# A change to a kernel

A Trainium2 kernel in Tile for eight cores. Each change is traced through the code before it is run; then its result is given, and at the end why.

## The inputs

From the reference program:

~~~python
kernel_name = 'mk_xattn_ffn_d2_seqx_r4_4a5bc8'
~~~

The reference program's inputs, by name, type and shape, before any split over the cores:

~~~text
x: bfloat16 [4, 512, 256]
ctx_1024: bfloat16 [4, 64, 256]
L0_xattn_tab_g: bfloat16 [256]
L0_xattn_tab_b: bfloat16 [256]
L0_xattn_vid_g: bfloat16 [256]
L0_xattn_vid_b: bfloat16 [256]
L0_xattn_Wq: bfloat16 [256, 768]
L0_xattn_Wk: bfloat16 [256, 768]
L0_xattn_Wv: bfloat16 [256, 768]
L0_xattn_q_g: bfloat16 [768]
L0_xattn_q_b: bfloat16 [768]
L0_xattn_k_g: bfloat16 [768]
L0_xattn_k_b: bfloat16 [768]
L0_xattn_Wo: bfloat16 [768, 256]
L0_xattn_bo: bfloat16 [256]
L0_ffn_w_gate: bfloat16 [1024, 256]
L0_ffn_w_up: bfloat16 [1024, 256]
L0_ffn_w_down: bfloat16 [256, 1024]
L1_xattn_W: bfloat16 [256, 512]
L1_xattn_b: bfloat16 [256]
L1_ffn_Wr: bfloat16 [256, 8]
L1_ffn_Wg: bfloat16 [8, 256, 512]
L1_ffn_Wu: bfloat16 [8, 256, 512]
L1_ffn_Wd: bfloat16 [8, 512, 256]
L1_ffn_Sg: bfloat16 [256, 512]
L1_ffn_Su: bfloat16 [256, 512]
L1_ffn_Sd: bfloat16 [512, 256]
~~~

## The kernel

This version passes the check below.

~~~python
from concourse import mybir
from concourse.masks import make_identity
F32 = mybir.dt.float32
BF = mybir.dt.bfloat16
FH = mybir.dt.float16
ALU = mybir.AluOpType
AF = mybir.ActivationFunctionType
AX = mybir.AxisListType
ET = mybir.EngineType
EPS = 1e-5
MAGIC = 12582912.0
P = 128
def input_shard_spec():
    return {
        "x": (("core_a", "core_b"), "hbm", None),
        "ctx_1024": (("core_a", "core_b"), None, None),
    }
def kernel(tc, ins, outs):
    nc = tc.nc
    out = outs[0]
    with (
        tc.sbuf_pool(name="cst", bufs=1) as cp,
        tc.sbuf_pool(name="at", bufs=1) as ap,
        tc.sbuf_pool(name="wk", bufs=2) as wp,
        tc.sbuf_pool(name="st", bufs=4) as sp,
        tc.psum_pool(name="ps", bufs=8) as pp,
    ):
        mine = cp.tile([P, 2, 256], BF, name="mine")
        with tc.manual_schedule(engines={ET.PE, ET.Activation, ET.DVE, ET.Pool, ET.SP}):
            body(tc, ins, cp, ap, wp, sp, pp, mine)
        every = cp.tile([P, 8, 2, 256], BF, name="every", tag="big")
        with tc.collective(replica_groups=[list(range(8))], shared_outs=[every[:]], sems=1) as cc:
            (recv,) = cc.sems
            cc.remote_dma_broadcast_einops(every[:], mine[:], remote_sem=recv, repeat="R p t f -> S p R t f")
            cc.wait_inc(recv, 16, acquire=[every[:]])
        nc.sync.dma_start(out=out[:, :, :].rearrange("b s d -> (b s) d").rearrange("(r t p) f -> p r t f", t=2, p=P), in_=every[:])
def body(tc, ins, cp, ap, wp, sp, pp, mine):
    nc = tc.nc
    V, S, G, PE, sy = nc.vector, nc.scalar, nc.gpsimd, nc.tensor, nc.sync
    x, ctxd = ins["x"], ins["ctx_1024"]
    def psf():
        return pp.tile([P, 512], F32, name="b", tag="b")
    def psb():
        return pp.tile([P, 1024], BF, name="bb", tag="b")
    def psh():
        return pp.tile([P, 1024], FH, name="bh", tag="b")
    def load(name, shape, ap_, eng, dt=BF):
        t = cp.tile(shape, dt, name=name)
        eng.dma_start(out=t[:], in_=ap_)
        return t
    def s1(name, w=1, bufs=None):
        return sp.tile([P, w], F32, name=name, bufs=bufs)
    xa = load("xa", [P, 2, 256], x[0, :, :].rearrange("(t p) f -> p t f", p=P), sy)
    xt_ = [xa[:, 0, :], xa[:, 1, :]]
    ctx = load("ctx", [64, 256], ctxd[0, :, :], S)
    vecs = cp.tile([32, 128], BF, name="vecs")
    idf = cp.tile([P, P], F32, name="idf")
    make_identity(nc, idf[:])
    vrow = {}
    r0 = 0
    for nm, n, eng in (("vid_g", 2, sy), ("vid_b", 2, sy), ("tab_g", 2, S), ("tab_b", 2, S), ("k_g", 6, G), ("k_b", 6, G), ("q_g", 6, G), ("q_b", 6, G)):
        eng.dma_start(out=vecs[r0:r0 + n, :], in_=ins["L0_xattn_" + nm][:].rearrange("(c p) -> c p", p=P))
        vrow[nm] = r0
        r0 += n
    S.preload_act_table_set("natural_log_exp_and_others")
    Wk = load("Wk", [P, 2, 768], ins["L0_xattn_Wk"][:, :].rearrange("(k p) n -> p k n", p=P), sy)
    Wq = load("Wq", [P, 2, 768], ins["L0_xattn_Wq"][:, :].rearrange("(k p) n -> p k n", p=P), sy)
    wgu = cp.tile([P, 16, 256], BF, name="wgu", tag="big")
    wraw = {"g": wgu[:, 0:8, :], "u": wgu[:, 8:16, :]}
    sy.dma_start(out=wraw["g"], in_=ins["L0_ffn_w_gate"][:, :].rearrange("(c p) n -> p c n", p=P))
    sy.dma_start(out=wraw["u"], in_=ins["L0_ffn_w_up"][:, :].rearrange("(c p) n -> p c n", p=P))
    Wv = load("Wv", [P, 2, 768], ins["L0_xattn_Wv"][:, :].rearrange("(k p) n -> p k n", p=P), sy)
    wraw["d"] = load("wd", [P, 2, 1024], ins["L0_ffn_w_down"][:, :].rearrange("(c p) n -> p c n", p=P), sy)[:]
    wflat = {n: w.rearrange("p a b -> p (a b)") for n, w in wraw.items()}
    Wo = load("Wo", [P, 6, 256], ins["L0_xattn_Wo"][:, :].rearrange("(c p) n -> p c n", p=P), sy)
    bo = load("bo", [1, 256], ins["L0_xattn_bo"][:].rearrange("(o n) -> o n", o=1), G)
    b1 = load("b1", [1, 256], ins["L1_xattn_b"][:].rearrange("(o n) -> o n", o=1), G)
    Wrb = load("Wrb", [P, 2, 8], ins["L1_ffn_Wr"][:, :].rearrange("(k p) n -> p k n", p=P), G)
    W1 = load("W1", [P, 2, 512], ins["L1_xattn_W"][:, :].rearrange("(c p) n -> p c n", p=P), sy)
    Eg, Eu, Ed = [], [], []
    srcs = [(ins["L1_ffn_Sg"][:, :], ins["L1_ffn_Su"][:, :], ins["L1_ffn_Sd"][:, :])]
    srcs += [(ins["L1_ffn_Wg"][e, :, :], ins["L1_ffn_Wu"][e, :, :], ins["L1_ffn_Wd"][e, :, :]) for e in range(8)]
    for i, (va, vb, vd_) in enumerate(srcs):
        Eg.append(load(f"Eg{i}", [P, 2, 512], va.rearrange("(k p) n -> p k n", p=P), sy))
        Eu.append(load(f"Eu{i}", [P, 2, 512], vb.rearrange("(k p) n -> p k n", p=P), sy))
        Ed.append(load(f"Ed{i}", [P, 4, 256], vd_.rearrange("(k p) n -> p k n", p=P), sy))
    def const_col(name, val):
        c = cp.tile([P, 1], F32, name=name)
        V.memset(c[:], val)
        return c
    c_eps2 = const_col("c_eps2", EPS * EPS)
    c_eps = const_col("c_eps", EPS)
    c_nmag = const_col("c_nmag", -MAGIC)
    mhalf = const_col("mhalf", -0.5)
    ones = cp.tile([P, P], BF, name="ones")
    V.memset(ones[:], 1.0)
    onesf = cp.tile([P, P], F32, name="onesf")
    V.memset(onesf[:], 1.0)
    inv64 = cp.tile([64, P], BF, name="inv64")
    V.memset(inv64[:], 1.0 / 64)
    kd = ap.tile([P, 6, 2, 64], F32, name="kd")
    V.memset(kd[:], 0.0)
    vdh = ap.tile([P, 6, 2, 64], FH, name="vdh")
    V.memset(vdh[:], 0.0)
    vdl = ap.tile([P, 6, 2, 64], FH, name="vdl")
    V.memset(vdl[:], 0.0)
    ident = cp.tile([P, P], BF, name="ident")
    V.tensor_copy(out=ident[:], in_=idf[:])
    identh = cp.tile([P, P], FH, name="identh")
    V.tensor_copy(out=identh[:], in_=idf[:])
    def stats(src, n):
        st = s1("bs", 6)
        V.bn_stats(out=st[:n, :], in_=src)
        mv = s1("mv", 2)
        V.bn_aggr(out=mv[:n, :], in_=st[:n, :])
        return mv
    def rstd_act(var, n, scale, biasc):
        l = s1("lnv")
        S.activation(l[:n, :], var, AF.Ln, bias=biasc[:n, :], scale=scale)
        r = s1("rst")
        S.activation(r[:n, :], l[:n, :], AF.Exp, scale=-0.5)
        return r
    def rstd_pow(var):
        v = s1("vpe")
        V.tensor_scalar(v[:], var, EPS, None, ALU.add)
        r = s1("rsp")
        G.tensor_tensor(out=r[:], in0=v[:], in1=mhalf[:], op=ALU.pow)
        return r
    mvx = [stats(xt_[0], P)]
    rx = [rstd_act(mvx[0][:, 1:2], P, 1.0 + EPS, c_eps2)]
    mvx.append(stats(xt_[1], P))
    rx.append(rstd_act(mvx[1][:, 1:2], P, 1.0 + EPS, c_eps2))
    mvc = stats(ctx[:, :], 64)
    rc = rstd_act(mvc[:64, 1:2], 64, 1.0, c_eps)
    pv = psb()
    PE.transpose(pv[:, 0:32], vecs[:, :], ident[:32, :32])
    xp = [psf(), psf()]
    for t in range(2):
        xn = wp.tile([P, 256], F32, name="xn", tag="xc")
        V.tensor_scalar(xn[:], xt_[t], mvx[t][:, 0:1], rx[t][:], ALU.subtract, ALU.mult)
        for k in range(2):
            PE.transpose(xp[k][:, t * P:(t + 1) * P], xn[:, k * P:(k + 1) * P], idf[:])
    cn = wp.tile([64, 256], F32, name="cn", tag="q1")
    V.tensor_scalar(cn[:], ctx[:], mvc[:64, 0:1], rc[:64, :], ALU.subtract, ALU.mult)
    pc = psf()
    for k in range(2):
        PE.transpose(pc[:, k * 64:(k + 1) * 64], cn[:, k * P:(k + 1) * P], idf[:64, :64])
    vc = cp.tile([P, 32], F32, name="vc")
    V.tensor_copy(out=vc[:], in_=pv[:, 0:32])
    kgs = cp.tile([P, 12], F32, name="kgs")
    V.tensor_scalar(kgs[:], vc[:, vrow["k_g"]:vrow["k_g"] + 12], 0.125, None, ALU.mult)
    qg0, qb0 = vrow["q_g"], vrow["q_b"]
    def col(nm, k):
        return vc[:, vrow[nm] + k:vrow[nm] + k + 1]
    c32 = ap.tile([P, 2, 64], F32, name="c32")
    ch = ap.tile([P, 2, 64], FH, name="ch")
    cl = ap.tile([P, 2, 64], FH, name="cl")
    for k in range(2):
        V.tensor_scalar(c32[:, k, :], pc[:, k * 64:(k + 1) * 64], col("tab_g", k), col("tab_b", k), ALU.mult, ALU.add)
    V.tensor_copy(out=ch[:], in_=c32[:])
    V.tensor_tensor(out=cl[:], in0=c32[:], in1=ch[:], op=ALU.subtract)
    y32 = ap.tile([P, 2, 256], F32, name="y32")
    yh = ap.tile([P, 2, 256], FH, name="yh")
    yl = ap.tile([P, 2, 256], FH, name="yl")
    for k in range(2):
        V.tensor_scalar(y32[:, k, :], xp[k][:, 0:256], col("vid_g", k), col("vid_b", k), ALU.mult, ALU.add)
        S.copy(yh[:, k, :], y32[:, k, :])
    kst = sp.tile([64, 2, 6], F32, name="kst")
    kps = []
    for h in range(2):
        p = psf()
        n = 0
        for k in range(2):
            for c_ in (ch, cl):
                PE.matmul(p[:64, 0:384], lhsT=c_[:, k, :], rhs=Wk[:, k, h * 384:(h + 1) * 384], start=(n == 0), stop=(n == 3))
                n += 1
        kps.append(p)
    V.tensor_tensor(out=yl[:], in0=y32[:], in1=yh[:], op=ALU.subtract)
    wqm = s1("wqm", 2, 1)
    Wqh = ap.tile([P, 2, 768], FH, name="Wqh")
    Wql = ap.tile([P, 2, 768], FH, name="Wql")
    junk = wp.tile([P, 1024], BF, name="junk", tag="hq")
    for k in range(2):
        S.activation(junk[:, 0:768], Wq[:, k, :], AF.Copy, scale=1.0 / 768, accum_out=wqm[:, k:k + 1])
    def wq_split(k):
        V.tensor_scalar(Wqh[:, k, :], Wq[:, k, :], wqm[:, k:k + 1], None, ALU.subtract)
        V.scalar_tensor_tensor(out=Wql[:, k, :], in0=Wq[:, k, :], scalar=wqm[:, k:k + 1], in1=Wqh[:, k, :], op0=ALU.subtract, op1=ALU.subtract)
    wq_split(0)
    qps = [psf() for _ in range(3)]
    def q_mm(k):
        for c in range(6):
            for n, (w_, y_) in enumerate(((Wqh, yh), (Wqh, yl), (Wql, yh))):
                PE.matmul(qps[c // 2][:, (c % 2) * 256:(c % 2) * 256 + 256], lhsT=w_[:, k, c * P:(c + 1) * P], rhs=y_[:, k, :], start=(k == 0 and n == 0 and c % 2 == 0), stop=(k == 1 and n == 2 and c % 2 == 1))
    for h in range(2):
        V.bn_stats(out=kst[:, h, :], in_=kps[h][:64, 0:384])
    kmv = sp.tile([64, 2], F32, name="kmv")
    V.bn_aggr(out=kmv[:], in_=kst[:].rearrange("p a b -> p (a b)"))
    rk = rstd_act(kmv[:, 1:2], 64, 1.0, c_eps)
    wq_split(1)
    asum = [s1(f"asum{i}", bufs=1) for i in range(3)]
    jw = wp.tile([P, 2048], BF, name="jw", tag="tb")
    S.activation(jw[:], wflat["g"], AF.Abs, accum_out=asum[0][:])
    kn = wp.tile([64, 768], F32, name="kn", tag="w4")
    for h in range(2):
        V.tensor_scalar(kn[:, h * 384:(h + 1) * 384], kps[h][:64, 0:384], kmv[:, 0:1], rk[:64, :], ALU.subtract, ALU.mult)
    q_mm(0)
    pk = psf()
    for c in range(6):
        PE.transpose(pk[:, c * 64:(c + 1) * 64], kn[:, c * P:(c + 1) * P], idf[:64, :64])
    q_mm(1)
    kT = wp.tile([P, 6, 64], F32, name="kT", tag="kT", bufs=1)
    V.tensor_tensor(out=kT[:], in0=pk[:, 0:384].rearrange("p (c j) -> p c j", c=6), in1=kgs[:, 0:6].unsqueeze(2).broadcast_to([P, 6, 64]), op=ALU.mult)
    V.tensor_tensor(out=kT[:], in0=kT[:], in1=kgs[:, 6:12].unsqueeze(2).broadcast_to([P, 6, 64]), op=ALU.add)
    for h in range(2):
        ps_ = slice(h * 64, (h + 1) * 64)
        V.tensor_tensor(out=kd[ps_, :, h, :], in0=kT[ps_, :, :], in1=vc[ps_, qg0:qg0 + 6].unsqueeze(2).broadcast_to([64, 6, 64]), op=ALU.mult)
    pvv = psf()
    for c in range(6):
        n = 0
        for k in range(2):
            for c_ in (ch, cl):
                PE.matmul(pvv[:, c * 64:(c + 1) * 64], lhsT=Wv[:, k, c * P:(c + 1) * P], rhs=c_[:, k, :], start=(n == 0), stop=(n == 3))
                n += 1
    qT = ap.tile([P, 6, 256], F32, name="qTa")
    qs = ap.tile([P, 6, 256], F32, name="qs")
    for i in range(3):
        sl = slice(i * 2, i * 2 + 2)
        S.copy(qT[:, sl, :], qps[i][:].rearrange("p (a b) -> p a b", a=2))
        S.activation(qs[:, sl, :], qps[i][:].rearrange("p (a b) -> p a b", a=2), AF.Square)
    v32 = ap.tile([P, 6, 64], F32, name="v32")
    S.copy(v32[:].rearrange("p c j -> p (c j)"), pvv[:, 0:384])
    for h in range(2):
        ps_ = slice(h * 64, (h + 1) * 64)
        G.tensor_copy(out=vdh[ps_, :, h, :], in_=v32[ps_, :, :])
        G.tensor_tensor(out=vdl[ps_, :, h, :], in0=v32[ps_, :, :], in1=vdh[ps_, :, h, :], op=ALU.subtract)
    Cb = ap.tile([P, 768], F32, name="Cb")
    pcb = [psf(), psf()]
    for c in range(6):
        for g_ in range(2):
            ps_ = slice(g_ * 64, (g_ + 1) * 64)
            PE.matmul(pcb[g_][:, c * 64:(c + 1) * 64], lhsT=vc[ps_, qb0 + c:qb0 + c + 1].broadcast_to([64, P]), rhs=kT[ps_, c, :], start=True, stop=True)
    for g_ in range(2):
        S.copy(Cb[:].rearrange("p (c g j) -> p c g j", c=6, g=2)[:, :, g_, :], pcb[g_][:, 0:384].rearrange("p (c j) -> p c j", c=6))
    rq = []
    for t in range(2):
        pq = psf()
        for c in range(6):
            PE.matmul(pq[:, 0:1], lhsT=qs[:, c, t * P:(t + 1) * P], rhs=onesf[:, 0:1], start=(c == 0), stop=(c == 5))
        rq.append(rstd_act(pq[:, 0:1], P, 1.0 / 768, c_eps))
    mw = [s1(f"mw{i}", bufs=1) for i in range(3)]
    rw = [s1(f"rw{i}", bufs=1) for i in range(3)]
    mw127 = s1("mw127", 3, 1)
    def wmean(i):
        pm = psf()
        PE.matmul(pm[:, 0:1], lhsT=onesf[:], rhs=asum[i][:], start=True, stop=True)
        V.tensor_scalar(mw[i][:], pm[:, 0:1], 1.0 / 262144, 1e-5, ALU.mult, ALU.max)
        V.reciprocal(out=rw[i][:], in_=mw[i][:])
        V.tensor_scalar(mw127[:, i:i + 1], mw[i][:], 1.0 / 127, None, ALU.mult)
    tbs = {}
    def tern(i, n):
        tb = wp.tile([P, 2048], BF, name="tb")
        for q in range(2):
            ta = wp.tile([P, 1024], F32, name="ta", bufs=1)
            G.tensor_scalar(ta[:], wflat[n][:, q * 1024:(q + 1) * 1024], rw[i][:], MAGIC, ALU.mult, ALU.add)
            S.activation(tb[:, q * 1024:(q + 1) * 1024], ta[:], AF.Sign, bias=c_nmag[:])
        tbs[n] = tb
    WT = {"d": cp.tile([P, 8, 256], BF, name="wTd"), "g": cp.tile([P, 2, 1024], BF, name="wTg"), "u": cp.tile([P, 2, 1024], BF, name="wTu")}
    def tern_T(n, q, eng):
        tb = tbs[n]
        p = psb()
        if n == "d":
            for i in range(4):
                for k in range(2):
                    c = q * 4 + i
                    PE.transpose(p[:, i * 256 + k * P:i * 256 + (k + 1) * P], tb[:, k * 1024 + c * P:k * 1024 + (c + 1) * P], ident[:])
            o = WT[n][:, q * 4:(q + 1) * 4, :].rearrange("p a b -> p (a b)")
        else:
            for c in range(8):
                PE.transpose(p[:, c * P:(c + 1) * P], tb[:, c * 256 + q * P:c * 256 + (q + 1) * P], ident[:])
            o = WT[n][:, q, :]
        if eng is V:
            V.tensor_copy(out=o, in_=p[:])
        else:
            S.copy(o, p[:])
    sims, mxs = [None, None], [None, None]
    def sim_mm(t):
        sim = wp.tile([P, 768], F32, name="sim", tag="w4")
        sims[t] = sim
        for h in range(2):
            p = psf()
            for i in range(3):
                c = h * 3 + i
                PE.matmul(p[:, i * P:(i + 1) * P], lhsT=qT[:, c, t * P:(t + 1) * P], rhs=kd[:, c, :, :].rearrange("p a b -> p (a b)"), start=True, stop=True)
            V.scalar_tensor_tensor(out=sim[:, h * 384:(h + 1) * 384], in0=p[:, 0:384], scalar=rq[t][:], in1=Cb[:, h * 384:(h + 1) * 384], op0=ALU.mult, op1=ALU.add)
    def h12(t):
        return sims[t][:].rearrange("p (h j) -> p h j", h=12)
    def sm_max(t):
        mx = s1("mx", 12)
        V.tensor_reduce(out=mx[:], in_=h12(t), axis=AX.X, op=ALU.max)
        V.tensor_tensor(out=h12(t), in0=h12(t), in1=mx[:].unsqueeze(2).broadcast_to([P, 12, 64]), op=ALU.subtract)
        S.activation(sims[t][:], sims[t][:], AF.Exp)
    def sm_norm(t):
        sm = s1("sm", 12)
        V.tensor_reduce(out=sm[:], in_=h12(t), axis=AX.X, op=ALU.add)
        rs = s1("rs", 12)
        V.reciprocal(out=rs[:], in_=sm[:])
        V.tensor_tensor(out=h12(t), in0=h12(t), in1=rs[:].unsqueeze(2).broadcast_to([P, 12, 64]), op=ALU.mult)
    VW = ap.tile([P, 6, 256], F32, name="VW")
    def vw():
        for cc in range(3):
            p = psf()
            for i in range(2):
                c = cc * 2 + i
                for n, v_ in enumerate((vdh, vdl)):
                    PE.matmul(p[:, i * 256:(i + 1) * 256], lhsT=v_[:, c, :, :].rearrange("p a b -> p (a b)"), rhs=Wo[:, c, :], start=(n == 0), stop=(n == 1))
            S.copy(VW[:, cc * 2:cc * 2 + 2, :], p[:].rearrange("p (a b) -> p a b", a=2))
    x1p = [None, None]
    def attn_out(t):
        AT = wp.tile([P, 768], F32, name="AT")
        for h in range(2):
            p = psf()
            for i in range(3):
                c = h * 3 + i
                PE.transpose(p[:, i * P:(i + 1) * P], sims[t][:, c * P:(c + 1) * P], idf[:])
            S.copy(AT[:, h * 384:(h + 1) * 384], p[:, 0:384])
        po = psf()
        PE.matmul(po[:, 0:256], lhsT=ident[:], rhs=xt_[t], start=True, stop=False)
        PE.matmul(po[:, 0:256], lhsT=ones[0:1, :], rhs=bo[:, :], start=False, stop=False)
        for c in range(6):
            PE.matmul(po[:, 0:256], lhsT=AT[:, c * P:(c + 1) * P], rhs=VW[:, c, :], start=False, stop=(c == 5))
        x1 = wp.tile([P, 256], F32, name="x1")
        S.copy(x1[:], po[:, 0:256])
        x1p[t] = x1
    F = [dict(), dict()]
    def f1(t):
        d, x1 = F[t], x1p[t]
        mv = stats(x1[:], P)
        r = rstd_pow(mv[:, 1:2])
        xc = wp.tile([P, 256], F32, name="xc")
        V.tensor_scalar(xc[:], x1[:], mv[:, 0:1], None, ALU.subtract)
        am = s1("am")
        V.tensor_reduce(out=am[:], in_=xc[:], axis=AX.X, op=ALU.max, apply_absolute_value=True)
        a = s1("a_")
        V.tensor_scalar(a[:], am[:], r[:], 1e-5, ALU.mult, ALU.max)
        ra = s1("ra")
        V.reciprocal(out=ra[:], in_=a[:])
        f = s1("f_")
        V.tensor_scalar(f[:], ra[:], r[:], 127.0, ALU.mult, ALU.mult)
        q1 = wp.tile([P, 256], F32, name="q1")
        V.tensor_scalar(q1[:], xc[:], f[:], MAGIC, ALU.mult, ALU.add)
        qq = wp.tile([P, 256], BF, name="qq")
        V.tensor_scalar(qq[:], q1[:], MAGIC, 127.0, ALU.subtract, ALU.min)
        sg = s1("sg", 2)
        V.tensor_scalar(sg[:], mw127[:, 0:2], a[:], None, ALU.mult)
        d["sg"] = sg
        p = psb()
        for k in range(2):
            PE.transpose(p[:, k * P:(k + 1) * P], qq[:, k * P:(k + 1) * P], ident[:])
        qTt = wp.tile([P, 256], BF, name="qT")
        S.copy(qTt[:], p[:, 0:256])
        d["qT"] = qTt
    def f2(t):
        d = F[t]
        hh = wp.tile([P, 1024], F32, name="hh", tag="w4")
        ah2 = s1("ah2", 2)
        d["hh"], d["ah2"] = hh, ah2
        sg = d["sg"]
        for h in range(2):
            pg, pu = psf(), psf()
            hs = slice(h * 512, (h + 1) * 512)
            for k in range(2):
                PE.matmul(pg[:], lhsT=d["qT"][:, k * P:(k + 1) * P], rhs=WT["g"][:, k, hs], start=(k == 0), stop=(k == 1))
            for k in range(2):
                PE.matmul(pu[:], lhsT=d["qT"][:, k * P:(k + 1) * P], rhs=WT["u"][:, k, hs], start=(k == 0), stop=(k == 1))
            gs = wp.tile([P, 512], F32, name="gs", tag="AT")
            S.activation(gs[:], pg[:], AF.Silu, scale=sg[:, 0:1])
            V.tensor_tensor(out=hh[:, hs], in0=gs[:], in1=pu[:], op=ALU.mult)
            V.tensor_reduce(out=ah2[:, h:h + 1], in_=hh[:, hs], axis=AX.X, op=ALU.max, apply_absolute_value=True)
    def f3(t):
        d = F[t]
        hh, ah2, sg = d["hh"], d["ah2"], d["sg"]
        ah = s1("ah")
        V.tensor_tensor(out=ah[:], in0=ah2[:, 0:1], in1=ah2[:, 1:2], op=ALU.max)
        V.tensor_scalar(ah[:], ah[:], sg[:, 1:2], 1e-5, ALU.mult, ALU.max)
        rh = s1("rh")
        V.reciprocal(out=rh[:], in_=ah[:])
        f2_ = s1("f2")
        V.tensor_scalar(f2_[:], rh[:], sg[:, 1:2], 127.0, ALU.mult, ALU.mult)
        sd = s1("sd")
        hq = wp.tile([P, 1024], BF, name="hq")
        hT = wp.tile([P, 1024], BF, name="hT")
        p = psb()
        for h in range(2):
            hs = slice(h * 512, (h + 1) * 512)
            V.tensor_scalar(hh[:, hs], hh[:, hs], f2_[:], MAGIC, ALU.mult, ALU.add)
            V.tensor_scalar(hq[:, hs], hh[:, hs], MAGIC, 127.0, ALU.subtract, ALU.min)
            for c in range(h * 4, h * 4 + 4):
                PE.transpose(p[:, c * P:(c + 1) * P], hq[:, c * P:(c + 1) * P], ident[:])
            S.copy(hT[:, hs], p[:, hs])
        V.tensor_scalar(sd[:], ah[:], mw127[:, 2:3], None, ALU.mult)
        d["hT"], d["sd"] = hT, sd
    def f4(t):
        d = F[t]
        pd = psf()
        for c in range(8):
            PE.matmul(pd[:, 0:256], lhsT=d["hT"][:, c * P:(c + 1) * P], rhs=WT["d"][:, c, :], start=(c == 0), stop=(c == 7))
        x2 = wp.tile([P, 256], F32, name="x2")
        V.scalar_tensor_tensor(out=x2[:], in0=pd[:, 0:256], scalar=d["sd"][:], in1=x1p[t][:], op0=ALU.mult, op1=ALU.add)
        d["x2"] = x2
    W1T = cp.tile([P, 2, 256], FH, name="W1T")
    W2T = cp.tile([P, 2, 256], BF, name="W2T")
    cst1 = cp.tile([P, 256], F32, name="cst1")
    Wr = cp.tile([P, 2, 8], F32, name="Wr")
    def w1_prep():
        w1m = s1("w1m", 2, 1)
        V.tensor_reduce(out=w1m[:], in_=W1[:, :, 0:256], axis=AX.X, op=ALU.add)
        V.tensor_scalar(w1m[:], w1m[:], 1.0 / 256, None, ALU.mult)
        W1c = cp.tile([P, 2, 256], FH, name="W1c")
        for e in range(2):
            V.tensor_scalar(W1c[:, e, :], W1[:, e, 0:256], w1m[:, e:e + 1], None, ALU.subtract)
        p1, p2 = psh(), psb()
        for k in range(2):
            for e in range(2):
                PE.transpose(p1[:, k * 256 + e * P:k * 256 + (e + 1) * P], W1c[:, e, k * P:(k + 1) * P], identh[:])
                PE.transpose(p2[:, k * 256 + e * P:k * 256 + (e + 1) * P], W1[:, e, 256 + k * P:256 + (k + 1) * P], ident[:])
        S.copy(W1T[:].rearrange("p a b -> p (a b)"), p1[:, 0:512])
        S.copy(W2T[:].rearrange("p a b -> p (a b)"), p2[:, 0:512])
        pcs = psf()
        for k in range(2):
            PE.matmul(pcs[:, k * P:(k + 1) * P], lhsT=ctx[:, k * P:(k + 1) * P], rhs=inv64[:, :], start=True, stop=True)
        cm = cp.tile([P, 2, P], FH, name="cm")
        S.copy(cm[:].rearrange("p a b -> p (a b)"), pcs[:, 0:256])
        pb = psf()
        PE.matmul(pb[:, 0:256], lhsT=ones[0:1, :], rhs=b1[:, :], start=True, stop=False)
        for k in range(2):
            PE.matmul(pb[:, 0:256], lhsT=cm[:, k, :], rhs=W2T[:, k, :], start=False, stop=(k == 1))
        S.copy(cst1[:], pb[:, 0:256])
        G.tensor_copy(out=Wr[:], in_=Wrb[:])
    def l1(t):
        d = F[t]
        x2 = d["x2"]
        x2b = wp.tile([P, 256], FH, name="x2b")
        S.copy(x2b[:], x2[:])
        mv = stats(x2[:], P)
        r = rstd_pow(mv[:, 1:2])
        x2c = wp.tile([P, 256], F32, name="x2c", tag="q1")
        G.tensor_tensor(out=x2c[:], in0=x2[:], in1=cst1[:], op=ALU.add)
        p = psh()
        for k in range(2):
            PE.transpose(p[:, k * P:(k + 1) * P], x2b[:, k * P:(k + 1) * P], identh[:])
        x2T = wp.tile([P, 256], FH, name="x2T")
        S.copy(x2T[:], p[:, 0:256])
        pl = psf()
        for k in range(2):
            PE.matmul(pl[:, 0:256], lhsT=x2T[:, k * P:(k + 1) * P], rhs=W1T[:, k, :], start=(k == 0), stop=(k == 1))
        x3 = wp.tile([P, 256], F32, name="x3")
        V.scalar_tensor_tensor(out=x3[:], in0=pl[:, 0:256], scalar=r[:], in1=x2c[:], op0=ALU.mult, op1=ALU.add)
        d["x3"] = x3
    def router_a(t):
        d = F[t]
        x3 = d["x3"]
        mv = stats(x3[:], P)
        r = rstd_pow(mv[:, 1:2])
        xm = wp.tile([P, 256], F32, name="xm", tag="xc")
        V.tensor_scalar(xm[:], x3[:], mv[:, 0:1], r[:], ALU.subtract, ALU.mult)
        p = psf()
        for k in range(2):
            PE.transpose(p[:, k * P:(k + 1) * P], xm[:, k * P:(k + 1) * P], idf[:])
        xT = wp.tile([P, 2, P], BF, name="xT")
        S.copy(xT[:].rearrange("p a b -> p (a b)"), p[:, 0:256])
        xTf = wp.tile([P, 2, P], F32, name="xTf")
        V.tensor_copy(out=xTf[:].rearrange("p a b -> p (a b)"), in_=p[:, 0:256])
        d["xT"], d["xTf"] = xT, xTf
    def router_b(t):
        d = F[t]
        pr = psf()
        for k in range(2):
            PE.matmul(pr[:, 0:8], lhsT=d["xTf"][:, k, :], rhs=Wr[:, k, :], start=(k == 0), stop=(k == 1))
        lg = s1("lg", 8)
        V.tensor_copy(out=lg[:], in_=pr[:, 0:8])
        m8 = s1("m8", 8)
        V.max(out=m8[:], in_=lg[:])
        nm = s1("nm")
        V.tensor_scalar(nm[:], m8[:, 0:1], m8[:, 1:2], -0.5, ALU.add, ALU.mult)
        th = s1("th", 8)
        S.activation(th[:], lg[:], AF.Tanh, bias=nm[:])
        mk = s1("mk", 8)
        V.tensor_scalar(mk[:], lg[:], m8[:, 1:2], 1.0 / (2.0 + 1e-20), ALU.is_ge, ALU.mult)
        w = s1("w_", 8)
        V.scalar_tensor_tensor(out=w[:], in0=th[:], scalar=1.0, in1=mk[:], op0=ALU.add, op1=ALU.mult)
        d["w"], d["acc"] = w, d["x3"]
    def gu(t, i):
        d = F[t]
        pg, pu = psf(), psf()
        for p, E in ((pg, Eg), (pu, Eu)):
            for m in range(4):
                for k in range(2):
                    PE.matmul(p[:, m * P:(m + 1) * P], lhsT=E[i][:, k, m * P:(m + 1) * P], rhs=d["xT"][:, k, :], start=(k == 0), stop=(k == 1))
        sg_ = wp.tile([P, 512], BF, name="sg_")
        S.activation(sg_[:], pg[:], AF.Silu)
        he = wp.tile([P, 512], BF, name="he")
        V.tensor_tensor(out=he[:], in0=sg_[:], in1=pu[:], op=ALU.mult)
        d["he"] = he
        return he
    def down(t, i, he):
        d = F[t]
        py = psf()
        for k in range(4):
            PE.matmul(py[:, 0:256], lhsT=he[:, k * P:(k + 1) * P], rhs=Ed[i][:, k, :], start=(k == 0), stop=(k == 3))
        if i == 8:
            V.scalar_tensor_tensor(out=mine[:, t, :], in0=py[:, 0:256], scalar=d["w"][:, 7:8], in1=d["acc"][:], op0=ALU.mult, op1=ALU.add)
            return
        na = wp.tile([P, 256], F32, name="acc", tag=f"acc{t}")
        if i == 0:
            V.tensor_tensor(out=na[:], in0=py[:, 0:256], in1=d["acc"][:], op=ALU.add)
        else:
            V.scalar_tensor_tensor(out=na[:], in0=py[:, 0:256], scalar=d["w"][:, i - 1:i], in1=d["acc"][:], op0=ALU.mult, op1=ALU.add)
        d["acc"] = na
    sim_mm(0)
    wmean(0)
    S.activation(jw[:], wflat["u"], AF.Abs, accum_out=asum[1][:])
    sm_max(0)
    sim_mm(1)
    wmean(1)
    tern(0, "g")
    vw()
    sm_norm(0)
    S.activation(jw[:], wflat["d"], AF.Abs, accum_out=asum[2][:])
    tern(1, "u")
    attn_out(0)
    sm_max(1)
    wmean(2)
    tern_T("g", 0, V)
    tern_T("g", 1, V)
    sm_norm(1)
    tern_T("u", 0, V)
    tern_T("u", 1, S)
    attn_out(1)
    tern(2, "d")
    f1(0)
    tern_T("d", 0, S)
    f2(0)
    tern_T("d", 1, V)
    f1(1)
    f3(0)
    f2(1)
    w1_prep()
    f4(0)
    l1(0)
    f3(1)
    router_a(0)
    f4(1)
    router_b(0)
    l1(1)
    hp = gu(0, 0)
    router_a(1)
    h2 = gu(0, 1)
    down(0, 0, hp)
    hp = h2
    router_b(1)
    for i in range(2, 9):
        h2 = gu(0, i)
        down(0, i - 1, hp)
        hp = h2
    h2 = gu(1, 0)
    down(0, 8, hp)
    hp = h2
    for i in range(1, 9):
        h2 = gu(1, i)
        down(1, i - 1, hp)
        hp = h2
    down(1, 8, hp)
~~~

## The check

Each version is built for the chip and then run in the instruction-level simulator with its race detector on. The run must end, and the outputs must be finite and agree with the reference within bounds. A version can fail by a data race, a semaphore race, a deadlock, NaN or inf, wrong values, a read of memory that it has not written, or a refusal by the build. The simulator fills memory that was never written with NaN and refuses most reads of bytes that still belong to an earlier tile. Tile gives a tile its slot at its first write; tiles of one tag take their slots in the order in which the code first writes them, while other ready work may be reordered; a deadlock over slots is found when the kernel is built.

## Change 1, to the kernel above

~~~diff
--- before.py
+++ after.py
@@ -53,26 +53,28 @@
     xa = load("xa", [P, 2, 256], x[0, :, :].rearrange("(t p) f -> p t f", p=P), sy)
     xt_ = [xa[:, 0, :], xa[:, 1, :]]
     ctx = load("ctx", [64, 256], ctxd[0, :, :], S)
-    vecs = cp.tile([32, 128], BF, name="vecs")
     idf = cp.tile([P, P], F32, name="idf")
     make_identity(nc, idf[:])
+    vecA = cp.tile([8, 128], BF, name="vecA")
+    vecB = cp.tile([24, 128], BF, name="vecB")
     vrow = {}
-    r0 = 0
-    for nm, n, eng in (("vid_g", 2, sy), ("vid_b", 2, sy), ("tab_g", 2, S), ("tab_b", 2, S), ("k_g", 6, G), ("k_b", 6, G), ("q_g", 6, G), ("q_b", 6, G)):
-        eng.dma_start(out=vecs[r0:r0 + n, :], in_=ins["L0_xattn_" + nm][:].rearrange("(c p) -> c p", p=P))
-        vrow[nm] = r0
-        r0 += n
+    for i, nm in enumerate(("vid_g", "vid_b", "tab_g", "tab_b")):
+        sy.dma_start(out=vecA[2 * i:2 * i + 2, :], in_=ins["L0_xattn_" + nm][:].rearrange("(c p) -> c p", p=P))
+        vrow[nm] = 2 * i
+    for i, nm in enumerate(("k_g", "k_b", "q_g", "q_b")):
+        G.dma_start(out=vecB[6 * i:6 * i + 6, :], in_=ins["L0_xattn_" + nm][:].rearrange("(c p) -> c p", p=P))
+        vrow[nm] = 8 + 6 * i
+    Wk = load("Wk", [P, 2, 768], ins["L0_xattn_Wk"][:, :].rearrange("(k p) n -> p k n", p=P), S)
+    Wq = load("Wq", [P, 2, 768], ins["L0_xattn_Wq"][:, :].rearrange("(k p) n -> p k n", p=P), S)
     S.preload_act_table_set("natural_log_exp_and_others")
-    Wk = load("Wk", [P, 2, 768], ins["L0_xattn_Wk"][:, :].rearrange("(k p) n -> p k n", p=P), sy)
-    Wq = load("Wq", [P, 2, 768], ins["L0_xattn_Wq"][:, :].rearrange("(k p) n -> p k n", p=P), sy)
+    Wv = load("Wv", [P, 2, 768], ins["L0_xattn_Wv"][:, :].rearrange("(k p) n -> p k n", p=P), sy)
     wgu = cp.tile([P, 16, 256], BF, name="wgu", tag="big")
     wraw = {"g": wgu[:, 0:8, :], "u": wgu[:, 8:16, :]}
     sy.dma_start(out=wraw["g"], in_=ins["L0_ffn_w_gate"][:, :].rearrange("(c p) n -> p c n", p=P))
     sy.dma_start(out=wraw["u"], in_=ins["L0_ffn_w_up"][:, :].rearrange("(c p) n -> p c n", p=P))
-    Wv = load("Wv", [P, 2, 768], ins["L0_xattn_Wv"][:, :].rearrange("(k p) n -> p k n", p=P), sy)
+    Wo = load("Wo", [P, 6, 256], ins["L0_xattn_Wo"][:, :].rearrange("(c p) n -> p c n", p=P), sy)
     wraw["d"] = load("wd", [P, 2, 1024], ins["L0_ffn_w_down"][:, :].rearrange("(c p) n -> p c n", p=P), sy)[:]
     wflat = {n: w.rearrange("p a b -> p (a b)") for n, w in wraw.items()}
-    Wo = load("Wo", [P, 6, 256], ins["L0_xattn_Wo"][:, :].rearrange("(c p) n -> p c n", p=P), sy)
     bo = load("bo", [1, 256], ins["L0_xattn_bo"][:].rearrange("(o n) -> o n", o=1), G)
     b1 = load("b1", [1, 256], ins["L1_xattn_b"][:].rearrange("(o n) -> o n", o=1), G)
     Wrb = load("Wrb", [P, 2, 8], ins["L1_ffn_Wr"][:, :].rearrange("(k p) n -> p k n", p=P), G)
@@ -88,12 +90,19 @@
         c = cp.tile([P, 1], F32, name=name)
         V.memset(c[:], val)
         return c
+    ones = cp.tile([P, P], BF, name="ones")
+    V.memset(ones[:], 1.0)
+    def warm(n):
+        p = psf()
+        for _ in range(n):
+            PE.matmul(p[:], lhsT=ones[:], rhs=ones[:, 0:1].broadcast_to([P, 512]), start=True, stop=True)
+    warm(10)
     c_eps2 = const_col("c_eps2", EPS * EPS)
     c_eps = const_col("c_eps", EPS)
     c_nmag = const_col("c_nmag", -MAGIC)
     mhalf = const_col("mhalf", -0.5)
-    ones = cp.tile([P, P], BF, name="ones")
-    V.memset(ones[:], 1.0)
+    onesh = cp.tile([P, 1], FH, name="onesh")
+    V.memset(onesh[:], 1.0)
     onesf = cp.tile([P, P], F32, name="onesf")
     V.memset(onesf[:], 1.0)
     inv64 = cp.tile([64, P], BF, name="inv64")
@@ -132,8 +141,6 @@
     rx.append(rstd_act(mvx[1][:, 1:2], P, 1.0 + EPS, c_eps2))
     mvc = stats(ctx[:, :], 64)
     rc = rstd_act(mvc[:64, 1:2], 64, 1.0, c_eps)
-    pv = psb()
-    PE.transpose(pv[:, 0:32], vecs[:, :], ident[:32, :32])
     xp = [psf(), psf()]
     for t in range(2):
         xn = wp.tile([P, 256], F32, name="xn", tag="xc")
@@ -146,12 +153,19 @@
     for k in range(2):
         PE.transpose(pc[:, k * 64:(k + 1) * 64], cn[:, k * P:(k + 1) * P], idf[:64, :64])
     vc = cp.tile([P, 32], F32, name="vc")
-    V.tensor_copy(out=vc[:], in_=pv[:, 0:32])
     kgs = cp.tile([P, 12], F32, name="kgs")
-    V.tensor_scalar(kgs[:], vc[:, vrow["k_g"]:vrow["k_g"] + 12], 0.125, None, ALU.mult)
+    pva = psb()
+    PE.transpose(pva[:, 0:8], vecA[:, :], ident[:8, :8])
+    V.tensor_copy(out=vc[:, 0:8], in_=pva[:, 0:8])
     qg0, qb0 = vrow["q_g"], vrow["q_b"]
     def col(nm, k):
         return vc[:, vrow[nm] + k:vrow[nm] + k + 1]
+    wqm = s1("wqm", 2, 1)
+    Wqh = ap.tile([P, 2, 768], FH, name="Wqh")
+    Wql = ap.tile([P, 2, 768], FH, name="Wql")
+    junk = wp.tile([P, 1024], BF, name="junk", tag="hq")
+    for k in range(2):
+        S.activation(junk[:, 0:768], Wq[:, k, :], AF.Copy, scale=1.0 / 768, accum_out=wqm[:, k:k + 1])
     c32 = ap.tile([P, 2, 64], F32, name="c32")
     ch = ap.tile([P, 2, 64], FH, name="ch")
     cl = ap.tile([P, 2, 64], FH, name="cl")
@@ -175,13 +189,14 @@
                 PE.matmul(p[:64, 0:384], lhsT=c_[:, k, :], rhs=Wk[:, k, h * 384:(h + 1) * 384], start=(n == 0), stop=(n == 3))
                 n += 1
         kps.append(p)
+    pvv = psf()
+    for c in range(6):
+        n = 0
+        for k in range(2):
+            for c_ in (ch, cl):
+                PE.matmul(pvv[:, c * 64:(c + 1) * 64], lhsT=Wv[:, k, c * P:(c + 1) * P], rhs=c_[:, k, :], start=(n == 0), stop=(n == 3))
+                n += 1
     V.tensor_tensor(out=yl[:], in0=y32[:], in1=yh[:], op=ALU.subtract)
-    wqm = s1("wqm", 2, 1)
-    Wqh = ap.tile([P, 2, 768], FH, name="Wqh")
-    Wql = ap.tile([P, 2, 768], FH, name="Wql")
-    junk = wp.tile([P, 1024], BF, name="junk", tag="hq")
-    for k in range(2):
-        S.activation(junk[:, 0:768], Wq[:, k, :], AF.Copy, scale=1.0 / 768, accum_out=wqm[:, k:k + 1])
     def wq_split(k):
         V.tensor_scalar(Wqh[:, k, :], Wq[:, k, :], wqm[:, k:k + 1], None, ALU.subtract)
         V.scalar_tensor_tensor(out=Wql[:, k, :], in0=Wq[:, k, :], scalar=wqm[:, k:k + 1], in1=Wqh[:, k, :], op0=ALU.subtract, op1=ALU.subtract)
@@ -191,12 +206,22 @@
         for c in range(6):
             for n, (w_, y_) in enumerate(((Wqh, yh), (Wqh, yl), (Wql, yh))):
                 PE.matmul(qps[c // 2][:, (c % 2) * 256:(c % 2) * 256 + 256], lhsT=w_[:, k, c * P:(c + 1) * P], rhs=y_[:, k, :], start=(k == 0 and n == 0 and c % 2 == 0), stop=(k == 1 and n == 2 and c % 2 == 1))
+    pvb = psb()
+    PE.transpose(pvb[:, 0:24], vecB[:, :], ident[:24, :24])
+    V.tensor_copy(out=vc[:, 8:32], in_=pvb[:, 0:24])
+    V.tensor_scalar(kgs[:], vc[:, 8:20], 0.125, None, ALU.mult)
     for h in range(2):
         V.bn_stats(out=kst[:, h, :], in_=kps[h][:64, 0:384])
     kmv = sp.tile([64, 2], F32, name="kmv")
     V.bn_aggr(out=kmv[:], in_=kst[:].rearrange("p a b -> p (a b)"))
     rk = rstd_act(kmv[:, 1:2], 64, 1.0, c_eps)
     wq_split(1)
+    v32 = ap.tile([P, 6, 64], F32, name="v32")
+    S.copy(v32[:].rearrange("p c j -> p (c j)"), pvv[:, 0:384])
+    for h in range(2):
+        ps_ = slice(h * 64, (h + 1) * 64)
+        G.tensor_copy(out=vdh[ps_, :, h, :], in_=v32[ps_, :, :])
+        G.tensor_tensor(out=vdl[ps_, :, h, :], in0=v32[ps_, :, :], in1=vdh[ps_, :, h, :], op=ALU.subtract)
     asum = [s1(f"asum{i}", bufs=1) for i in range(3)]
     jw = wp.tile([P, 2048], BF, name="jw", tag="tb")
     S.activation(jw[:], wflat["g"], AF.Abs, accum_out=asum[0][:])
@@ -214,25 +239,18 @@
     for h in range(2):
         ps_ = slice(h * 64, (h + 1) * 64)
         V.tensor_tensor(out=kd[ps_, :, h, :], in0=kT[ps_, :, :], in1=vc[ps_, qg0:qg0 + 6].unsqueeze(2).broadcast_to([64, 6, 64]), op=ALU.mult)
-    pvv = psf()
-    for c in range(6):
-        n = 0
-        for k in range(2):
-            for c_ in (ch, cl):
-                PE.matmul(pvv[:, c * 64:(c + 1) * 64], lhsT=Wv[:, k, c * P:(c + 1) * P], rhs=c_[:, k, :], start=(n == 0), stop=(n == 3))
-                n += 1
     qT = ap.tile([P, 6, 256], F32, name="qTa")
-    qs = ap.tile([P, 6, 256], F32, name="qs")
+    qs = ap.tile([P, 6, 256], FH, name="qs")
     for i in range(3):
         sl = slice(i * 2, i * 2 + 2)
         S.copy(qT[:, sl, :], qps[i][:].rearrange("p (a b) -> p a b", a=2))
-        S.activation(qs[:, sl, :], qps[i][:].rearrange("p (a b) -> p a b", a=2), AF.Square)
-    v32 = ap.tile([P, 6, 64], F32, name="v32")
-    S.copy(v32[:].rearrange("p c j -> p (c j)"), pvv[:, 0:384])
-    for h in range(2):
-        ps_ = slice(h * 64, (h + 1) * 64)
-        G.tensor_copy(out=vdh[ps_, :, h, :], in_=v32[ps_, :, :])
-        G.tensor_tensor(out=vdl[ps_, :, h, :], in0=v32[ps_, :, :], in1=vdh[ps_, :, h, :], op=ALU.subtract)
+        S.activation(qs[:, sl, :], qps[i][:].rearrange("p (a b) -> p a b", a=2), AF.Square, scale=0.0625)
+    rq = []
+    def row_stat(t):
+        pq = psf()
+        for c in range(6):
+            PE.matmul(pq[:, 0:1], lhsT=qs[:, c, t * P:(t + 1) * P], rhs=onesh[:], start=(c == 0), stop=(c == 5))
+        rq.append(rstd_act(pq[:, 0:1], P, 256.0 / 768, c_eps))
     Cb = ap.tile([P, 768], F32, name="Cb")
     pcb = [psf(), psf()]
     for c in range(6):
@@ -241,21 +259,14 @@
             PE.matmul(pcb[g_][:, c * 64:(c + 1) * 64], lhsT=vc[ps_, qb0 + c:qb0 + c + 1].broadcast_to([64, P]), rhs=kT[ps_, c, :], start=True, stop=True)
     for g_ in range(2):
         S.copy(Cb[:].rearrange("p (c g j) -> p c g j", c=6, g=2)[:, :, g_, :], pcb[g_][:, 0:384].rearrange("p (c j) -> p c j", c=6))
-    rq = []
-    for t in range(2):
-        pq = psf()
-        for c in range(6):
-            PE.matmul(pq[:, 0:1], lhsT=qs[:, c, t * P:(t + 1) * P], rhs=onesf[:, 0:1], start=(c == 0), stop=(c == 5))
-        rq.append(rstd_act(pq[:, 0:1], P, 1.0 / 768, c_eps))
-    mw = [s1(f"mw{i}", bufs=1) for i in range(3)]
+    row_stat(0)
+    mwc = s1("mwc", 3, 1)
     rw = [s1(f"rw{i}", bufs=1) for i in range(3)]
-    mw127 = s1("mw127", 3, 1)
     def wmean(i):
         pm = psf()
         PE.matmul(pm[:, 0:1], lhsT=onesf[:], rhs=asum[i][:], start=True, stop=True)
-        V.tensor_scalar(mw[i][:], pm[:, 0:1], 1.0 / 262144, 1e-5, ALU.mult, ALU.max)
-        V.reciprocal(out=rw[i][:], in_=mw[i][:])
-        V.tensor_scalar(mw127[:, i:i + 1], mw[i][:], 1.0 / 127, None, ALU.mult)
+        V.tensor_scalar(mwc[:, i:i + 1], pm[:, 0:1], 1.0 / 262144, 1e-5, ALU.mult, ALU.max)
+        V.reciprocal(out=rw[i][:], in_=mwc[:, i:i + 1])
     tbs = {}
     def tern(i, n):
         tb = wp.tile([P, 2048], BF, name="tb")
@@ -335,23 +346,25 @@
     def f1(t):
         d, x1 = F[t], x1p[t]
         mv = stats(x1[:], P)
-        r = rstd_pow(mv[:, 1:2])
         xc = wp.tile([P, 256], F32, name="xc")
         V.tensor_scalar(xc[:], x1[:], mv[:, 0:1], None, ALU.subtract)
+        r = rstd_pow(mv[:, 1:2])
         am = s1("am")
         V.tensor_reduce(out=am[:], in_=xc[:], axis=AX.X, op=ALU.max, apply_absolute_value=True)
         a = s1("a_")
-        V.tensor_scalar(a[:], am[:], r[:], 1e-5, ALU.mult, ALU.max)
-        ra = s1("ra")
-        V.reciprocal(out=ra[:], in_=a[:])
+        V.tensor_scalar(a[:], am[:], 1.0 / 127, 1e-5 * EPS ** 0.5 / 127, ALU.mult, ALU.max)
         f = s1("f_")
-        V.tensor_scalar(f[:], ra[:], r[:], 127.0, ALU.mult, ALU.mult)
+        V.reciprocal(out=f[:], in_=a[:])
         q1 = wp.tile([P, 256], F32, name="q1")
         V.tensor_scalar(q1[:], xc[:], f[:], MAGIC, ALU.mult, ALU.add)
         qq = wp.tile([P, 256], BF, name="qq")
         V.tensor_scalar(qq[:], q1[:], MAGIC, 127.0, ALU.subtract, ALU.min)
         sg = s1("sg", 2)
-        V.tensor_scalar(sg[:], mw127[:, 0:2], a[:], None, ALU.mult)
+        V.tensor_scalar(sg[:], mwc[:, 0:2], a[:], r[:], ALU.mult, ALU.mult)
+        fl = s1("fl")
+        V.reciprocal(out=fl[:], in_=sg[:, 1:2])
+        V.tensor_scalar(fl[:], fl[:], 1e-5 / 127, None, ALU.mult)
+        d["fl"] = fl
         d["sg"] = sg
         p = psb()
         for k in range(2):
@@ -380,12 +393,10 @@
         d = F[t]
         hh, ah2, sg = d["hh"], d["ah2"], d["sg"]
         ah = s1("ah")
-        V.tensor_tensor(out=ah[:], in0=ah2[:, 0:1], in1=ah2[:, 1:2], op=ALU.max)
-        V.tensor_scalar(ah[:], ah[:], sg[:, 1:2], 1e-5, ALU.mult, ALU.max)
-        rh = s1("rh")
-        V.reciprocal(out=rh[:], in_=ah[:])
+        V.tensor_scalar(ah[:], ah2[:, 0:1], ah2[:, 1:2], 1.0 / 127, ALU.max, ALU.mult)
+        V.tensor_tensor(out=ah[:], in0=ah[:], in1=d["fl"][:], op=ALU.max)
         f2_ = s1("f2")
-        V.tensor_scalar(f2_[:], rh[:], sg[:, 1:2], 127.0, ALU.mult, ALU.mult)
+        V.reciprocal(out=f2_[:], in_=ah[:])
         sd = s1("sd")
         hq = wp.tile([P, 1024], BF, name="hq")
         hT = wp.tile([P, 1024], BF, name="hT")
@@ -397,7 +408,7 @@
             for c in range(h * 4, h * 4 + 4):
                 PE.transpose(p[:, c * P:(c + 1) * P], hq[:, c * P:(c + 1) * P], ident[:])
             S.copy(hT[:, hs], p[:, hs])
-        V.tensor_scalar(sd[:], ah[:], mw127[:, 2:3], None, ALU.mult)
+        V.tensor_scalar(sd[:], ah[:], sg[:, 1:2], mwc[:, 2:3], ALU.mult, ALU.mult)
         d["hT"], d["sd"] = hT, sd
     def f4(t):
         d = F[t]
@@ -441,10 +452,10 @@
         x2 = d["x2"]
         x2b = wp.tile([P, 256], FH, name="x2b")
         S.copy(x2b[:], x2[:])
+        x2c = wp.tile([P, 256], F32, name="x2c", tag="q1")
+        G.tensor_tensor(out=x2c[:], in0=x2[:], in1=cst1[:], op=ALU.add)
         mv = stats(x2[:], P)
         r = rstd_pow(mv[:, 1:2])
-        x2c = wp.tile([P, 256], F32, name="x2c", tag="q1")
-        G.tensor_tensor(out=x2c[:], in0=x2[:], in1=cst1[:], op=ALU.add)
         p = psh()
         for k in range(2):
             PE.transpose(p[:, k * P:(k + 1) * P], x2b[:, k * P:(k + 1) * P], identh[:])
@@ -517,34 +528,36 @@
             V.scalar_tensor_tensor(out=na[:], in0=py[:, 0:256], scalar=d["w"][:, i - 1:i], in1=d["acc"][:], op0=ALU.mult, op1=ALU.add)
         d["acc"] = na
     sim_mm(0)
-    wmean(0)
+    row_stat(1)
+    sim_mm(1)
     S.activation(jw[:], wflat["u"], AF.Abs, accum_out=asum[1][:])
     sm_max(0)
-    sim_mm(1)
+    wmean(0)
+    vw()
+    tern(0, "g")
+    sm_norm(0)
     wmean(1)
-    tern(0, "g")
-    vw()
-    sm_norm(0)
-    S.activation(jw[:], wflat["d"], AF.Abs, accum_out=asum[2][:])
+    sm_max(1)
     tern(1, "u")
     attn_out(0)
-    sm_max(1)
-    wmean(2)
+    w1_prep()
+    sm_norm(1)
+    S.activation(jw[:], wflat["d"], AF.Abs, accum_out=asum[2][:])
     tern_T("g", 0, V)
     tern_T("g", 1, V)
-    sm_norm(1)
+    wmean(2)
+    f1(0)
+    tern(2, "d")
+    attn_out(1)
     tern_T("u", 0, V)
     tern_T("u", 1, S)
-    attn_out(1)
-    tern(2, "d")
-    f1(0)
+    S.preload_act_table_set("silu_and_others")
+    f2(0)
+    f1(1)
     tern_T("d", 0, S)
-    f2(0)
     tern_T("d", 1, V)
-    f1(1)
     f3(0)
     f2(1)
-    w1_prep()
     f4(0)
     l1(0)
     f3(1)
~~~

### Trace

1. The diff, hunk by hunk.
 - Vector rows: `vecs` becomes `vecA` [8,128] and `vecB` [24,128]. `Wk` and `Wq` move to the Activation queue, `Wv` and `Wo` load earlier.
 - `ones` moves up, `warm(10)` takes one PSUM tile of tag "b", and `onesh` is new.
 - The `pv` transpose goes. `pva` and later `pvb` fill `vc`, and `kgs` is written after `pvb`. The `junk` sums move up.
 - `pvv` and `v32`/`vdh`/`vdl` move earlier.
 - `qs` becomes FH with scale 0.0625, and `row_stat` replaces the `rq` loop.
 - `mw`/`mw127` become `mwc`. f1 and f3 get rescaled quantities and `fl`. `x2c` moves up in l1.
 - The main sequence is reordered: `row_stat(1)`, `wmean`, `sm_max`, `w1_prep`, `f1(0)`, `tern(2, "d")`, and the `jw` activation over `wflat["d"]`. `silu_and_others` is preloaded.

2. Do the new vector rows land where they are read? `vrow` gives vid_g 0, vid_b 2, tab_g 4, tab_b 6, k_g 8, k_b 14, q_g 20, q_b 26. `vc[:, 0:8]` is written from `pva` before the first `col(...)`, which needs only columns 0 to 7. `vc[:, 8:32]` is written from `pvb` before `kgs`, `kd` and `Cb`. `kgs` takes 8:20, that is k_g and k_b. `ident[:8, :8]` and `ident[:24, :24]` match the 8 and 24 rows. Closed.

3. Does `warm` read anything unwritten? `V.memset(ones[:], 1.0)` stands just before it. Its tile has ten full [128,512] fp32 writes, one bank each, all `start=True`, and no reader; the slot is free after the tenth matmul. The moving operand is `ones[:, 0:1]` with step 0, in bounds. Closed.

4. Do the PSUM slots still turn over, with 8 of tag "b"? In order of first write: warm, xp0, xp1, pc, pva, kps0, kps1, pvv fill eight. pvb, qps0 to qps2 and pk come next and need five slots: warm's is free, and xp was read by the `y32` lines, pc by `c32` and pva by the `vc` copy, all earlier. pcb0 and pcb1 need two more: kps0 and kps1 are read by `kn` before `pk` is written. `row_stat(0)` finds a slot too: pvv was read by the `v32` copy above. `sim_mm(0)`, `row_stat(1)` and `sim_mm(1)` need five more; the readers of pvb, qps0 to qps2 and pk all precede. No wait points forward.

5. Is the row statistic the same? The square of 0.0625·q is q²/256; the sum is then scaled by 256/768, giving the mean of q². `qs` and `onesh` are both FH. `rq[0]` is appended before `sim_mm(0)`, and `rq[1]` before `sim_mm(1)`. Closed.

6. Does f1/f3 keep its values? Before: f = 127·r/(am·r) = 127/am. Now a = am/127 and f = 1/a, equal. `sg` was mw·am·r/127 and is now mwc·a·r, equal. In f3, ah = max(ah2)/127, f2 = 1/ah, and sd = ah·sg1·mwc2, equal to the old product. The floor `fl` = 1e-5/(127·sg1) scales back to the old 1e-5; the first floor differs only for nearly constant rows. `fl` is written in f1(t) before f3(t). Closed.

7. Are all three `mwc` columns written in time? `wmean(0)`, `wmean(1)` and `wmean(2)` all precede `f1(0)`, and `asum[i]` precedes each `wmean(i)`: g early, u before `sm_max(0)`, d before `tern_T("g", 0, V)`. `rw[i]` also precedes `tern(i, ...)`. Closed for data.

8. Does the moved `jw` activation keep slots available? `jw = wp.tile([P, 2048], BF, name="jw", tag="tb")` is a single tile, written three times: for g, u and d. `tb = wp.tile([P, 2048], BF, name="tb")` has the default tag "tb" too, and `wk` has `bufs=2`. So two slots serve jw, tb(g), tb(u), tb(d), in that order of first write.
 - First write of jw: slot 0.
 - `tern(0, "g")`: tb(g) takes slot 1.
 - `tern(1, "u")`: tb(u) needs slot 0 or slot 1 back.
 Slot 1 is held until `tern_T("g", 1, V)`, which stands later. Slot 0 is held until jw's last access, now `S.activation(jw[:], wflat["d"], AF.Abs, accum_out=asum[2][:])`, which stands after `tern(1, "u")`, `attn_out(0)`, `w1_prep()` and `sm_norm(1)`.
 In the version before, the d activation stood one line above `tern(1, "u")`, so slot 0 was already released there.

9. Can the d activation run before the blocked write? Both are Activation instructions: tb(u)'s first write is `S.activation(tb[:, q * 1024:...], ta[:], AF.Sign, ...)`. The body runs in `tc.manual_schedule(engines={ET.PE, ET.Activation, ...})`, which names Activation, so that engine should take the written order. The Trainium skill's PSUM page states that the ScalarE queue is strict FIFO, so nothing behind a waiting instruction passes it on the chip either. The Sign write waits for slot 0; slot 0 waits for the d activation; the d activation sits behind the Sign write. The other way out, slot 1, needs tb(g)'s transposes. PE meets those only after `attn_out(0)` and `w1_prep()`, whose `S.copy` evacuations are also behind the Sign write on Activation. The cycle closes both ways.

10. Could reordering dissolve it? The d activation depends only on the `wd` load and the earlier jw write, so a free scheduler could hoist it. The `manual_schedule` wrapper around the body speaks against that. This is the remaining doubt.

11. Other tags. "w4": kn, sim0, sim1, hh0, hh1; sim1 needs kn, read by the pk transposes, hh0 needs sim0, read in `attn_out(0)`, and hh1 needs sim1, read in `attn_out(1)`. "AT": both AT tiles are consumed before `f2(0)`. "xc" and "q1": readers precede each reuse. `ta` with `bufs=1` is consumed by each Sign. After tb(u), tb(d) would need tb(g)'s slot, whose transposes precede `tern(2, "d")`. SBUF use does not grow, since `qs` is now FH.

12. Weighing: the arithmetic, the vector rows and the PSUM rotation hold. The one fault is the "tb" rotation, where tb(u) asks for a slot that jw gives up only later on the same engine. It does not depend on data or timing and should surface while slots are assigned in the build, before any value is computed. The forecast is a deadlock over slots.

Verdict before the run: it deadlocks (chance of passing: 6 in 100).

### Result

The version deadlocked.

~~~text
concourse.bass_interp.DeadlockException: Deadlock detected!
Tile every_1515 (needed by I-1517, InstRemoteDMABroadcastHostgenTriggerAnt from kernel.py::32) is waiting for a slot of tag 'big' of pool 'cst' (bufs=1); all of that tag's slots are held by wgu_138.
Tile ta_558 (needed by I-559, InstTensorScalarPtr from kernel.py::275) is waiting for a slot of tag 'ta' (without tag= or offset=, a tile's tag is its name) of pool 'wk' (bufs=1); all of that tag's slots are held by ta_555.
Tile tb_554 (needed by I-557, InstActivation from kernel.py::276) is waiting for a slot of tag 'tb' (without tag= or offset=, a tile's tag is its name) of pool 'wk' (bufs=2); all of that tag's slots are held by jw_373, tb_534.
If the tiles on a line above must be live at the same time, raise bufs= for their tag or give some of them another tag.
Core 0, ins I-560, InstActivation from kernel.py::276 deadlocked waiting for instruction I-559, InstTensorScalarPtr from kernel.py::275 to complete in instruction I-560
Core 0, ins I-560, InstActivation from kernel.py::276 deadlocked waiting for instruction I-557, InstActivation from kernel.py::276 to start in instruction I-560
Core 0, ins I-566, InstTensorCopy from kernel.py::336 deadlocked waiting for instruction I-560, InstActivation from kernel.py::276 to start in instruction I-566
Core 0, ins I-571, InstTensorCopy from kernel.py::336 deadlocked waiting for instruction I-566, InstTensorCopy from kernel.py::336 to start in instruction I-571
Core 0, ins I-575, InstMatmult from kernel.py::341 deadlocked waiting for instruction I-566, InstTensorCopy from kernel.py::336 to complete in instruction I-575
Core 0, ins I-576, InstMatmult from kernel.py::341 deadlocked waiting for instruction I-566, InstTensorCopy from kernel.py::336 to complete in instruction I-576
Core 0, ins I-576, InstMatmult from kernel.py::341 deadlocked waiting for instruction I-575, InstMatmult from kernel.py::341 to start in instruction I-576
[cut]
~~~

## Trying a fix

Steps 8 and 9 found it: tb_554 is tb(u), blocked at I-557 by jw_373 and tb_534, the tile tb(g). I-560 on Activation waits behind it. The moved sum over `wflat["d"]` must precede `tern(1, "u")`; the `ta` and `big` lines likely follow from that.

~~~diff
--- before.py
+++ after.py
@@ -539,9 +539,9 @@
     wmean(1)
     sm_max(1)
+    S.activation(jw[:], wflat["d"], AF.Abs, accum_out=asum[2][:])
     tern(1, "u")
     attn_out(0)
     w1_prep()
     sm_norm(1)
-    S.activation(jw[:], wflat["d"], AF.Abs, accum_out=asum[2][:])
     tern_T("g", 0, V)
     tern_T("g", 1, V)
~~~

The last access of `jw` now precedes `tern(1, "u")`, so tb(u) gets its slot. tb(d) then needs the slot of tb(g), whose transposes precede `tern(2, "d")`; two slots suffice. The sum still precedes `wmean(2)`, and no tile is added. Remaining risk lies in what the deadlock hid: the rounding of `qs` to FH, the rescaled f1 and f3, and the table preload. Each looks sound, so a pass is likely. Chance of passing: 88 in 100.

The patched version passed the check.

The pass confirms that moving the `wflat["d"]` sum before `tern(1, "u")` lets the program end with values within bounds; it was not run on a chip. The patch cures the fault. It gives up the sum's later place: on Activation it now precedes the copies of `attn_out(0)` and `w1_prep()`. A tag of its own for `jw` would also take it out of this rotation, if SBUF has room for it; it was not tried. The hunks hidden by the deadlock passed together; none was tested alone.

## Why change 1 failed

A slot of a rotating tag returns only after its tile's last access, and here `tc.manual_schedule` keeps each engine to the written order. So that access must not wait behind the write that asks for the slot, unless another slot of the tag comes free without waiting behind that write. Here the other slot was that of tb(g), and its transposes waited behind the same write through `attn_out(0)`. That a slot is taken at the first write comes from the check's text.

In the passing kernel the d activation stood directly above `tern(1, "u")`, which protected it.

By the check's text a deadlock over slots is found when the kernel is built, so nothing reaches a chip.

The trace in hindsight. Steps 8 and 9 decided it, and they hold. The waits of I-566 on I-560 and of I-575 on I-566 fit step 9's account of `attn_out(0)` stuck behind the Sign.

Step 9's "should take the written order" was an inference from the `tc.manual_schedule` line; step 10 left open whether the d activation might be hoisted. The result settles that doubt: it was not. The patched version passed, which agrees with steps 4 and 11 that the other tags add no deadlock of their own, and with steps 5 to 7 on the values.

To carry over. When instructions are reordered under a manual schedule, list each rotating tag's tiles by first write and last access, a scratch tile rewritten late included. Check that every needed slot is released by work that does not itself wait behind the blocked write, whether on that engine or through another.
